# A change to a kernel

A Trainium2 kernel in raw Bass. Each change is traced through the code before it is run; then its result is given, and at the end why.

## The inputs

From the reference program:

~~~python
kernel_name = 'mk_decoder_postln_d2_seqx_r8_2d2056'
~~~

The reference program's inputs, by name, type and shape:

~~~text
x: float32 [2, 512, 128]
ctx_768: float32 [2, 77, 96]
mask_BxS_bf1: bool [2, 512]
mask_BxS2_bf1: bool [2, 77]
L0_attn_w_attn: float32 [128, 384]
L0_attn_w_proj: float32 [128, 128]
L0_xattn_Wq: float32 [128, 128]
L0_xattn_Wk: float32 [96, 128]
L0_xattn_Wv: float32 [96, 128]
L0_xattn_W_film_in: float32 [128, 256]
L0_xattn_b_film_in: float32 [256]
L0_xattn_W_film_out: float32 [128, 256]
L0_xattn_b_film_out: float32 [256]
L0_xattn_g_norm_in: float32 [128]
L0_xattn_b_norm_in: float32 [128]
L0_xattn_g_norm_out: float32 [128]
L0_xattn_b_norm_out: float32 [128]
L0_xattn_g_ffn: float32 [128]
L0_xattn_b_ffn: float32 [128]
L0_xattn_W1: float32 [128, 512]
L0_xattn_b1: float32 [512]
L0_xattn_W2: float32 [512, 128]
L0_xattn_b2: float32 [128]
L0_xattn_log_dt: float32 [128]
L0_xattn_A_re: float32 [128, 64]
L0_xattn_A_im: float32 [128, 64]
L0_xattn_C_re: float32 [128, 64]
L0_xattn_C_im: float32 [128, 64]
L0_xattn_D_skip: float32 [128]
L0_xattn_mod_gate: float32 []
L0_ffn_sim_matrix: float32 [128, 16]
L0_ffn_gates: float32 [16]
L0_ffn_q_proj: float32 [16, 128, 64]
L0_ffn_k_proj: float32 [16, 128, 64]
L0_ffn_v_proj: float32 [16, 128, 64]
L0_ffn_o_proj: float32 [16, 64, 128]
L1_attn_Wq: float32 [64, 128]
L1_attn_Wk: float32 [64, 128]
L1_attn_Wv: float32 [64, 128]
L1_attn_Qc: float32 [8, 64, 64]
L1_attn_Vc: float32 [8, 64, 128]
L1_attn_Wa_w: float32 [512, 128]
L1_attn_Wa_b: float32 [512]
L1_attn_Wo: float32 [128, 1024]
L1_attn_gamma: float32 [128]
L1_attn_beta: float32 [128]
L1_xattn_Wq: float32 [128, 128]
L1_xattn_bq: float32 [128]
L1_xattn_Wk: float32 [96, 128]
L1_xattn_bk: float32 [128]
L1_xattn_Wv: float32 [96, 128]
L1_xattn_bv: float32 [128]
L1_xattn_Wo: float32 [128, 128]
L1_xattn_bo: float32 [128]
L1_ffn_Wg: float32 [128, 16]
L1_ffn_W1: float32 [16, 128, 256]
L1_ffn_b1: float32 [16, 256]
L1_ffn_W11: float32 [16, 128, 256]
L1_ffn_b11: float32 [16, 256]
L1_ffn_W2: float32 [16, 256, 128]
L1_ffn_b2: float32 [16, 128]
L1_ffn_Ws1: float32 [128, 512]
L1_ffn_bs1: float32 [512]
L1_ffn_Ws11: float32 [128, 512]
L1_ffn_bs11: float32 [512]
L1_ffn_Ws2: float32 [512, 128]
L1_ffn_bs2: float32 [128]
~~~

## The kernel

This version passes the check below. Parts that the changes do not touch are left out, as marked.

~~~python
from contextlib import ExitStack
import numpy as np
import concourse.bass as bass
from concourse import mybir
F32 = mybir.dt.float32
BF16 = mybir.dt.bfloat16
U8 = mybir.dt.uint8
U32 = mybir.dt.uint32
ALU = mybir.AluOpType
ACT = mybir.ActivationFunctionType
AX = mybir.AxisListType
P = 128
B, T, C = 2, 512, 128
NT = B * T // P
HT = NT // B
# ... lines 16 to 44 left out
        self.ps, self.filled, self.drained, self.use = ps, filled, drained, use
# ... lines 46 to 54 left out
        self.core, self.uses = core, [0] * BANKS
# ... lines 56 to 66 left out
        self.banks = ctx.enter_context(nc.psum_tensor("banks", [P, BANKS, 512], F32))
        self.bank = [self.banks[:, k] for k in range(BANKS)]
        self.filled = [self.sem(f"bank{k}_filled") for k in range(BANKS)]
        self.drained = [self.sem(f"bank{k}_drained") for k in range(BANKS)]
        self.ring = Ring(self)
# ... lines 72 to 85 left out
    def tile(self, name, shape, dt=F32, ctx=None):
        return (ctx or self.ctx).enter_context(self.nc.sbuf_tensor(name, shape, dt))
    def resident(self, name, shape, dt=F32, ctx=None):
# ... lines 89 to 104 left out
        self.core, self.at, self.end = core, at, end
    def __call__(self, name, shape, dt=F32):
# ... lines 107 to 111 left out
    def resident(self, name, shape, dt=F32):
        self.core.tiles[name] = self(name, shape, dt)
# ... lines 114 to 116 left out
        self.core = core
# ... lines 118 to 127 left out
        self.core = core
# ... lines 129 to 137 left out
    def dve(self, dve, step, src, dst, eps=1e-5, ready=None):
# ... lines 139 to 162 left out
    def act(self, act, step):
        k = self.on_act % 2
        self.on_act += 1
        act.wait_ge(self.variance_ready, self.on_act)
        step(act.activation(self.log[:, k], self.var[:, k], ACT.Ln))
        act.activation(self.root[:, k], self.log[:, k], ACT.Exp, scale=-0.5).then_inc(self.root_ready, 1)
# ... lines 169 to 173 left out
def load_all(core, x):
    io = core.io
    plan = [("lin", "ident", None, F32, None)]
    plan += [("x", x[:, HT * b:HT * b + HT], io["x"][b].rearrange("(i p) c -> p i c", p=P)) for b in range(B)]
    plan += [("lin", n, None, F32, None) for n in ("w_attn", "head_of", "causal", "lin_w_proj")]
# ... lines 179 to 192 left out
    core.ident16, core.bias16 = (core.tile(n, [P, P], BF16) for n in ("ident16", "bias16"))
    core.size = core.tile("x_size", [P, NT + NE])
    core.gates = core.nc.dram_tensor("ea_gates", [NE, B, T], F32, kind="Internal").ap()
    core.rounded, core.w_split = core.sem("ea_operands_rounded"), core.sem("ea_weights_split")
    named = [p for p in plan if p[0] != "x"]
    for group, name, shape, dt, _ in named:
        if name in KEPT:
            core.resident(name, shape or list(io[name].shape), dt)
    core.experts_at = core.room("experts_room", EXPERTS_ROOM, core.experts)
    core.first_at = core.room("first_room", FIRST_ROOM, core.early)
    core.first = Region(core, core.first_at, core.first_at + FIRST_ROOM)
    for group, name, shape, dt, _ in named:
# ... lines 205 to 207 left out
    core.first.resident("near", [P, P, LB])
    plan = send(core, [p if p[0] == "x" else (p[0], whole(core.tiles[p[1]]), io[p[1]] if p[4] is None else p[4])
                for p in plan])
    core.to_load_first = [p for p in plan if p[0] == "ssk"]
    core.to_load = [p for p in plan if p[0] != "ssk"]
def load_waves(core, waves, experts):
    io = core.io
    core.waves_to_load = send(core, [("kernel_dft", whole(waves.resident(n, [P, LT, T])), io[n].rearrange("(l p) f -> p l f", p=P))
                for n in ("cos_lag", "sin_lag")])
    experts.resident("w_qkv", list(io["w_qkv"].shape))
    experts.resident("w_o", [P, NE // 2, P])
    core.experts_to_load = send(core, [("ea", whole(core.tiles["w_qkv"]), io["w_qkv"]),
                ("ea", whole(core.tiles["w_o"]), io["w_o"].rearrange("(j e) d c -> (e d) j c", e=2))])
def whole(tile):
    return tile[tuple(slice(None) for _ in tile.shape)]
def late(core, plan, group, name, shape=None, dt=F32, src=None):
# ... lines 224 to 227 left out
    io, plan = core.io, []
# ... lines 229 to 236 left out
    io, plan = core.io, []
# ... lines 238 to 241 left out
    core.slots = core.nc.dram_tensor("em_slots", [SLOTS * P, ROW], F32, kind="Internal").ap()
    core.results = core.nc.dram_tensor("em_results", [(2 * NT + SLOTS) * P, P], F32, kind="Internal").ap()
    core.pool_dma = [core.sem(f"em_pool_dma{n}_landed") for n in range(NT)]
# ... lines 245 to 254 left out
    for group, _, _ in plan:
        counts[group] = counts.get(group, 0) + 16
    for group, n in counts.items():
        core.loaded[group] = (core.sem(f"{group}_loaded"), n)
    return plan
def linear_attention(core, sb, kernel, x, out):
    H, D = 16, C // 16
    STRIPS, SH = 4, 4
# ... lines 263 to 269 left out
    xT = sb("lin_xT", [P, HT, P])
# ... lines 271 to 277 left out
    strip_head = sb("lin_strip_head", [P, SH])
    same_head = sb("lin_same_head", [P, 2, P])
    exp_of = sb("lin_exp_of", [P, 2, 512])
    relu_of = sb("lin_relu_of", [P, 2, 512])
    q_strip = sb("lin_q_strip", [P, 2, SH, P])
    scores = sb("lin_scores", [P, 2, STRIPS, SH, P])
    state = sb("lin_state", [P, 2, 2, P])
    den = sb("lin_den", [P, 2, P])
    yT = sb("lin_yT", [P, 2, P])
    features = []
    for b in range(B):
        lo, hi = HT * b, HT * b + HT
        features += [(f"q{b}", qT[:, lo:hi], P), (f"k{b}", kT[:, lo:hi], P),
                     (f"ks{b}0", k_rows[:, lo:lo + 2], None), (f"ks{b}1", k_rows[:, lo + 2:hi], None)]
    def order():
        out = [("features", 0), ("score", 0), ("features", 1)]
# ... lines 294 to 304 stand in the diff
    scored = core.banks[:, 0:STRIPS, :].rearrange("p r (j t) -> p r j t", j=SH)
    pads_ready = sem("pads_ready")
    elu_exp = sem("elu_exp")
    k_rows_relu = sem("k_rows_relu")
    elu_done = [sem(f"elu{b}_done") for b in range(B)]
    v_ready = sem("v_ready")
    heads_ready = sem("heads_ready")
    strip_ready = sem("strip_ready")
    scores_ready, scores_masked = sem("scores_ready"), sem("scores_masked")
    summed = sem("summed")
    state_ready = sem("state_ready")
    out_ready = sem("out_ready")
    def strip(r):
        return slice(SW * r, SW * r + SW)
    def half(b):
        return slice(HT * b, HT * b + HT)
# ... lines 321 to 324 left out
    def tensor(pe):
        core.wait_loaded(pe, "x", "lin")
# ... lines 327 to 344 left out
        def score(g):
# ... lines 346 to 352 left out
        def gather(g):
# ... lines 354 to 376 left out
            for side in range(2):
                for j in range(SH):
                    for r in range(STRIPS):
                        w = one_pad[:, strip(j)] if side else v_pad[:, g, r, strip(j)]
                        ins = pe.matmul(s.ps[strip(r), side * P:(side + 1) * P], w, scores[:, g % 2, r, j],
# ... lines 382 to 384 left out
        def project(g):
# ... lines 386 to 389 left out
        return {"features": project_features, "score": score, "gather": gather, "project": project}
    def scalar(act):
        def features_of(b):
# ... lines 393 to 397 left out
            for n in range(4 * b, 4 * b + 4):
                name, _, _ = features[n]
# ... lines 400 to 420 left out
        return {"features": features_of}
    def gpsimd(pool, step):
# ... lines 423 to 430 left out
        def features_of(b):
            for n in range(4 * b, 4 * b + 4):
                name, dst, _ = features[n]
# ... lines 434 to 451 left out
        return {"pads": pads, "strips": strips, "features": features_of}
    def vector(dve, step):
        def heads():
            core.wait_loaded(dve, "x", "lin")
# ... lines 456 to 461 left out
        def features_of(b):
            for n in range(4 * b, 4 * b + 4):
                name, dst, _ = features[n]
# ... lines 465 to 474 left out
        def mask(g):
# ... lines 476 to 478 left out
            dve.tensor_tensor(scores[:, g % 2].rearrange("p r j t -> p (r j) t"),
# ... lines 480 to 488 left out
                              same_head[:, :, :].rearrange("p a c -> p (a c)"), ALU.mult
                              ).then_inc(state_ready, 1)
        def divide(g):
            s = ring[f"y{g}"]
            s.ready(dve)
            step(dve.reciprocal(den[:, g % 2], s.ps[:, P:2 * P]))
            if g >= 2:
                ring[f"o{g - 2}"].ready(dve)
            dve.tensor_tensor(yT[:, g % 2], s.ps[:, 0:P], den[:, g % 2], ALU.mult).then_inc(s.drained, 1)
        def add(g):
            s = ring[f"o{g}"]
            s.ready(dve)
            dve.tensor_tensor(out[:, g], s.ps[:, 0:P], x[:, g], ALU.add).then_inc(s.drained, 1)
            if g % HT == HT - 1:
                s.taken(dve)
        def norm(b):
# ... lines 505 to 513 stand in the diff
K_TOP = 32
class StateSpaceKernel:
    def __init__(self, core, region):
        def sb(name, shape, dt=F32):
            return region("ssk_" + name, shape, dt)
        def sem(name):
            return core.sem("ssk_" + name)
        self.core, self.t = core, core.tiles
        self.wave = [sb(f"near_wave{n}", [P, P, LB]) for n in range(2)]
        self.angle = sb("far_angle", [P, P, LA])
        self.dt = sb("dt", [P, P])
        self.zr = sb("zr", [P, P])
        self.turn = sb("turn", [P, P])
        self.small = [sb(f"small{n}", [P, P]) for n in range(10)]
        self.round = sb("round", [P, 1])
        self.far = self.t["far"]
        self.near = self.t["near"]
# ... lines 531 to 540 left out
        self.near_done, self.far_done = core.sem("near_done"), core.sem("far_done")
        self.taps_out, self.taps_in = core.sem("taps_out"), core.sem("taps_in")
    def half(self, n):
        return slice(n * P // 2, (n + 1) * P // 2)
# ... lines 545 to 567 left out
    def near_turns(self, act, n):
        act.wait_ge(self.turn_ready, 1)
        for b in range(LB):
            act.activation(self.wave[n][:, :, b], self.turn[:, :], ACT.Identity, scale=float(b),
                           bias=self.t["ssk_phase"][:, 1 + n:2 + n]).then_inc(self.angles, 1)
    def far_turns(self, act):
        for a in range(LA):
            act.activation(self.angle[:, :, a], self.turn[:, :], ACT.Identity, scale=float(LB * a),
                           bias=self.t["ssk_phase"][:, 0:1]).then_inc(self.angles, 1)
    def wholes(self, act, which, n):
        act.wait_ge(self.round_ready, 1)
        act.wait_ge(self.angles, LB * (n + 1) if which == "near" else 2 * LB + LA)
# ... lines 580 to 592 left out
    def near_sizes_of(self, act):
        act.wait_ge(self.z_ready, 1)
        for b in range(LB):
            act.activation(self.near[:, :, b], self.zr[:, :], ACT.Exp, scale=float(b)).then_inc(self.sizes, 1)
    def far_sizes_of(self, act, lags):
        act.wait_ge(self.fractions, self.turn_of("far", 1))
        for a in lags:
            act.activation(self.far[:, :, a], self.zr[:, :], ACT.Exp, scale=float(LB * a)
# ... lines 601 to 630 left out
    def sizes_inverted(self, dve, step):
        are, aim = (self.t["modes"][:, n] for n in (0, 1))
        re, im = (self.small[n][:, :] for n in (6, 7))
        step(dve.tensor_tensor(re, are, are, ALU.mult))
        step(dve.tensor_tensor(im, aim, aim, ALU.mult))
        step(dve.tensor_tensor(re, re, im, ALU.add))
        step(dve.reciprocal(re, re))
    def weights(self, dve, step):
        are, aim = (self.t["modes"][:, n] for n in (0, 1))
        em, cm, re, nr, ni, q = (self.small[n][:, :] for n in (4, 5, 6, 8, 9, 1))
        step(dve.tensor_tensor(cm, nr, are, ALU.mult))
        step(dve.tensor_tensor(q, ni, aim, ALU.mult))
        step(dve.tensor_tensor(cm, cm, q, ALU.add))
        dve.scalar_tensor_tensor(cm, cm, 2.0, re, ALU.mult, ALU.mult).then_inc(self.weights_ready, 1)
        step(dve.tensor_tensor(em, ni, are, ALU.mult))
        step(dve.tensor_tensor(q, nr, aim, ALU.mult))
# ... lines 647 to 654 stand in the diff
            for n, weight in enumerate((self.small[5], self.small[4])):
                w = self.wave[n][:, d]
                step.mark(pool.tensor_tensor(w, w, spread(weight[:, d], 2, shape), ALU.mult))
        step.wait()
        for d in parts:
            w = [x[:, d] for x in self.wave]
            step.mark(pool.tensor_tensor(w[0], w[0], w[1], ALU.add))
        step.wait()
        pool.wait_ge(self.sizes, LB)
        for d in parts:
            pool.tensor_tensor(self.near[:, d], self.wave[0][:, d], self.near[:, d], ALU.mult).then_inc(self.near_done, 1)
# ... lines 666 to 678 stand in the diff
                                self.near[:, 32 * j + d], start=True, stop=True, skip_group_check=True)
        ins.then_inc(slot.filled, 1)
    def turn_lags(self, sp, slot, lags):
        slot.taken(sp)
        for j in range(4):
            sp.dma_start(self.scratch[:, 32 * j:32 * j + 32].rearrange("(a b) d -> a b d", b=LB),
                         lags[32 * j:32 * j + 32]).then_inc(self.taps_out, 16)
        sp.wait_ge(self.taps_out, 64)
# ... lines 687 to 693 stand in the diff
    sb, late = core.first, core.tail
    def sem(name):
        return core.sem("xa_" + name)
    ident = t["ident"]
    rows = {n: t["rows"][:, a:b] for n, (a, b) in core.rows.items()}
    bias = {n: t["cols"][:, a:b] for n, (a, b) in core.cols.items()}
    xT = sb("xa_xT", [P, HT, P])
    qT = sb("xa_qT", [P, HT, P])
    k_wide = sb("xa_k_wide", [P, B, H, G])
    v = sb("xa_v", [G, B, P])
    mask_row = sb("xa_mask_row", [1, B, G])
    text_weight = sb("xa_text_weight", [P, NT])
    ones = sb("xa_ones", [1, P])
    score = sb("xa_score", [P, 2, H, G])
    left = sb("xa_left", [P, 2, H, G])
    top = sb("xa_top", [P, 2, 4, H, 8])
    prob = sb("xa_prob", [P, 2, H, G])
    total = sb("xa_total", [P, 2, H])
    mean = sb("xa_mean", [P, NT, G])
    u = sb("xa_u", [P, NT, P])
    film_const = sb("xa_film_const", [P, 2, 2, P])
    norm_cols = sb("xa_norm_cols", [P, 2])
    b1 = sb("xa_b1_moved", [P, 4])
    for name in ("taps", "kernel_re", "kernel_im"):
        late.resident(name, [P, LT, P])
    meanT = late("xa_meanT", [G, NT, P])
    cT = late("xa_cT", [P, NT, P])
    film = late("xa_film", [P, NT, 4, P])
    part = [late(f"xa_part{n}", [P, LT, P]) for n in range(4)]
    yr, yi = part[0], part[2]
    xt = late("xa_xt", [P, NT, P])
    lags = late("xa_lags", [P, LB, HD2])
    h = late("xa_h", [P, NT, P])
    hT = late("xa_hT", [P, NT, P])
# ... lines 728 to 736 stand in the diff
    order = [("mean", 0), ("film", 0), ("forth", 0), ("back", 0), ("mean", 1), ("film", 1), ("up", 0), ("forth", 1),
             ("down", 0), ("back", 1), ("up", 1), ("down", 1)]
    plan = ["taps", "norm_cols", "b1", "kernel_re", "kernel_im"]
    for stage, b in order[:2]:
        plan += work[b][stage]
    ring.update(core.ring.plan(plan, (6, 7)))
    ring.update(core.ring.plan([n for stage, b in order[2:] for n in work[b][stage]], (3, 4, 5, 6, 0, 1, 2, 7)))
    consts_ready, ones_ready = sem("consts_ready"), sem("ones_ready")
    selected, shifted = sem("selected"), sem("shifted")
    exps = sem("exps")
    mean_ready = sem("mean_ready")
    weighed, total_ready = sem("weighed"), sem("total_ready")
    w1_ready = sem("w1_ready")
    carried_ready = sem("carried_ready")
    unit_ready, normed = sem("unit_ready"), sem("normed")
    u_ready = sem("u_ready")
# ... lines 753 to 758 left out
    def half(b):
        return slice(HT * b, HT * b + HT)
# ... lines 761 to 764 left out
    def sync(sp):
        core.kernel.turn_lags(sp, ring["taps"], lags)
    def tensor(pe):
        def consts():
            core.wait_loaded(pe, "xa")
            s = ring["keys"]
# ... lines 771 to 773 left out
            s = ring["values"]
# ... lines 775 to 780 left out
            s = ring["consts"]
            s.claim(pe)
            pe.matmul(s.ps[:, :], ones[:, :], t["film_bias"][:, :], start=True, stop=True).then_inc(s.filled, 1)
        def queries(b):
            pe.wait_ge(x_ready, HT * (b + 1))
# ... lines 786 to 794 left out
        def score(g):
            ring[f"q{g // HT}"].taken(pe)
            if g == 0:
                ring["keys"].taken(pe)
                pe.wait_ge(consts_ready, 2)
# ... lines 800 to 818 left out
        def kernel_of():
            core.wait_loaded(pe, "kernel_dft")
            pe.wait_ge(core.kernel.taps_in, 16)
# ... lines 822 to 836 left out
        def film_of(b):
            ring["values"].taken(pe)
# ... lines 839 to 895 left out
        return {"consts": consts, "queries": queries, "score": score, "taps": lambda: core.kernel.multiply(pe, ring["taps"]),
                "columns": columns_of, "kernel": kernel_of, "mean": mean_of, "film": film_of, "forth": forth,
                "back": back, "up": up_of, "down": down, "busy": lambda: keep_busy(pe, x, 8)}
    def scalar(act, step):
# ... lines 900 to 903 left out
        def values():
            move("values", v[:, :, :], lambda s: s.ps[0:G, 0:B * P])
        def queries(b):
            move(f"xT{b}", xT[:, :])
            move(f"q{b}", qT[:, :])
        def scores(g):
            if g >= 2:
                act.wait_ge(shifted, g - 1)
            move(f"s{g}", score[:, g % 2], lambda s: s.ps[:, 0:H * G].rearrange("p (h g) -> p h g", h=H))
        def exp(g):
# ... lines 914 to 928 left out
        def taps():
            move("taps", lags[:, :, :], lambda s: s.ps[:, :].rearrange("p (d b) -> p b d", b=LB))
# ... lines 931 to 946 left out
        return {"values": values, "queries": queries, "scores": scores, "exp": exp, "context": context, "turned": turned, "gelu": gelu,
                "taps": taps, "columns": columns_of, "kernel": kernel_of, "round": round_experts}
    def gpsimd(pool, step):
        def affine(b):
# ... lines 951 to 954 left out
        def shift(g):
# ... lines 956 to 959 left out
            pool.tensor_tensor(prob[:, k], score[:, k], spread(top[:, k, 0, :, 0], 2, [P, H, G]),
# ... lines 961 to 991 left out
        def move_bias(b):
            pool.wait_ge(x_ready, HT * (b + 1))
# ... lines 994 to 999 left out
        return {"affine": affine, "shift": shift, "weigh": weigh, "average": average, "scale": scale, "skip": skip, "bias": move_bias,
                "add_bias": add_bias, "split": split_experts}
    def vector(dve, step):
        def norm_in(b):
            dve.wait_ge(x_ready, HT * (b + 1))
            core.norm.dve(dve, step, x[:, half(b)], u[:, half(b)], ready=unit_ready)
        def select(g):
            k = g % 2
            ring[f"s{g}"].taken(dve)
            for r in range(K_TOP // 8):
                src = left if r else score
# ... lines 1011 to 1078 left out
        def norm_ff(b):
            core.norm.dve(dve, step, xt[:, half(b)], h[:, half(b)], ready=h_ready)
        def finish(b):
# ... lines 1082 to 1087 left out
            s.taken(dve)
            core.norm.dve(dve, step, xt[:, hb], xt[:, hb])
            step.wait()
            step(dve.tensor_tensor(xt[:, hb], xt[:, hb], spread(rows["g_out"], 1, [P, HT, P]), ALU.mult))
            dve.wait_ge(x_bias_ready, b + 1)
            step(dve.tensor_tensor(xt[:, hb], xt[:, hb], x_bias[:, hb], ALU.add))
            core.norm.dve(dve, step, xt[:, hb], out[:, hb])
            if b < B - 1:
                var, root = core.norm.last()
                step(dve.tensor_tensor(core.size[:, hb], var, root, ALU.mult))
                step.mark(dve.scalar_tensor_tensor(core.size[:, hb], core.size[:, hb], float(C), root, ALU.mult,
                                                   ALU.mult))
        def setup():
            core.wait_loaded(dve, "xa")
            s = ring["keys"]
            s.ready(dve)
# ... lines 1104 to 1110 stand in the diff
            step(dve.tensor_copy(text_weight[:, :], t["mask_text"][:, :]))
            step.mark(dve.tensor_scalar(text_weight[:, :], text_weight[:, :], 1.0 / H, None, ALU.mult))
            step.mark(dve.memset(total[:, :, :], 0.0))
            s = ring["consts"]
            s.ready(dve)
            const = s.ps[:, :].rearrange("p (o k c) -> p o k c", o=2, k=2)
            step.mark(dve.tensor_scalar(film_const[:, :, 0], const[:, :, 0], rows["mod_gate"], 1.0, ALU.mult,
                                        ALU.add))
            dve.tensor_scalar(film_const[:, :, 1], const[:, :, 1], rows["mod_gate"], None, ALU.mult
                              ).then_inc(s.drained, 1)
            s.taken(dve)
            step.wait()
        def move_b1():
            s = ring["b1"]
            s.ready(dve)
            dve.tensor_tensor(b1[:, :], s.ps[:, 0:4], bias["xa_b1"], ALU.add).then_inc(s.drained, 1)
        def begin():
            dve.memset(ones[:, :], 1.0).then_inc(ones_ready, 1)
        return {"begin": begin, "setup": setup, "norm_in": norm_in, "select": select, "invert": invert, "b1": move_b1,
                "film": film_of, "scale": scale, "multiply": multiply, "combine": combine, "modulate": modulate,
                "norm_ff": norm_ff, "finish": finish}
    return {"sync": sync, "tensor": tensor, "scalar": scalar, "gpsimd": gpsimd, "vector": vector}
def first_layers(core, x, mid, out):
    nc = core.nc
    lin_at = core.first.end - LIN_ROOM
    core.tail = Region(core, lin_at, core.first.end)
    experts = Region(core, core.experts_at, core.experts_at + EXPERTS_ROOM)
    kernel = core.kernel = StateSpaceKernel(core, experts)
    waves = Region(core, core.experts_at, core.experts_at + 2 * LT * T * 4)
    load_waves(core, waves, Region(core, waves.end, waves.end + 2 * LT * T * 4))
# ... lines 1141 to 1165 stand in the diff
            two["taps"]()
            two["columns"]()
            two["queries"](1)
            two["score"](4)
            two["kernel"]()
            two["score"](5)
            two["mean"](0)
            two["film"](0)
            two["score"](6)
            two["score"](7)
            two["forth"](0)
            two["back"](0)
            two["mean"](1)
            two["film"](1)
            two["up"](0)
            two["forth"](1)
            two["down"](0)
            two["back"](1)
            two["up"](1)
            two["down"](1)
            two["busy"]()
        @block.scalar
        def _(act):
            step = core.steps(act, "act")
            one, two = lin["scalar"](act), ssm["scalar"](act, step)
            kernel.issue_loads(act)
            load_exp_and_log(act)
            kernel.rates(act)
            kernel.small_waves(act)
            one["features"](0)
            one["features"](1)
# ... lines 1197 to 1202 stand in the diff
            kernel.near_sizes_of(act)
            kernel.load_waves(act)
            for which in ("near", "far"):
                for n in range(2):
# ... lines 1207 to 1229 stand in the diff
            two["exp"](4)
            two["scores"](6)
            two["exp"](5)
            two["scores"](7)
            two["exp"](6)
            two["round"]()
            two["exp"](7)
            core.norm.act(act, step)
            two["context"](1)
            two["turned"](0)
            two["gelu"](0)
            load_exp_and_log(act)
            core.norm.act(act, step)
            two["turned"](1)
            core.norm.act(act, step)
            two["gelu"](1)
            load_exp_and_log(act)
            for _ in range(2 * B - 1):
                core.norm.act(act, step)
            core.keep("act", step)
        @block.gpsimd
        def _(pool):
            step = core.steps(pool, "pool")
            one, two = lin["gpsimd"](pool, step), ssm["gpsimd"](pool, step)
            kernel.constants(pool)
            one["pads"]()
            for g in range(NT):
                one["strips"](g)
                if g == 1:
# ... lines 1259 to 1269 stand in the diff
                if g + 1 < NT and g + 1 != HT:
                    two["shift"](g + 1)
                two["average"](g)
                if g + 1 == HT:
                    two["shift"](HT)
                elif g == HT:
                    two["skip"](0)
            two["skip"](1)
            for b in range(B):
                two["bias"](b)
            two["add_bias"](0)
            for n in range(3):
                two["split"](n)
            two["add_bias"](1)
            core.keep("pool", step)
        @block.vector
        def _(dve):
            step = core.steps(dve, "dve")
            one, two = lin["vector"](dve, step), ssm["vector"](dve, step)
            kernel.turns(dve, step)
# ... lines 1290 to 1297 stand in the diff
                    one["mask"](g + 1)
                if g == 0:
                    kernel.sizes_inverted(dve, step)
# ... lines 1301 to 1306 stand in the diff
                    kernel.fraction(dve, "far", g - 4)
                if g:
                    one["add"](g - 1)
# ... lines 1310 to 1322 stand in the diff
            two["invert"](3)
            two["select"](4)
            two["norm_in"](1)
            two["film"](0)
            two["select"](5)
            two["invert"](4)
            two["select"](6)
            two["invert"](5)
            two["multiply"](0)
            two["combine"](0)
            two["select"](7)
            two["invert"](6)
            two["invert"](7)
            two["modulate"](0)
            two["norm_ff"](0)
            two["film"](1)
# ... lines 1339 to 1347 left out
NE, HD = 16, 64
def expert_attention(core, x, out):
    nc = core.nc
    t = core.tiles
    with ExitStack() as ctx:
        def sb(name, shape, dt=F32):
# ... lines 1354 to 1359 left out
        xT = sb("xT", [P, NT, P])
# ... lines 1361 to 1395 left out
        ring = core.ring.plan(["xT0", "size", "xT1", "logit"], range(4, BANKS))
        ring.update(core.ring.plan([f"unit{g}_{j}" for g in range(NT) for j in range(PAIRS)], range(4)))
        plan = []
# ... lines 1399 to 1403 left out
        ring.update(core.ring.plan(plan, (4, 5, 6)))
        ring.update(core.ring.plan(["gateT0", "gateT1", "out0"], (7,)))
        ring.update(core.ring.plan(["out1"], (3,)))
# ... lines 1407 to 1414 left out
        def half(b):
            return slice(HT * b, HT * b + HT)
        keep_busy = KeepBusy(core, 4)
        with nc.Block() as block:
            @block.sync
            def _(sp):
# ... lines 1421 to 1425 left out
                for b in range(B):
                    for n in range(2):
                        one = core.gates[n:NE:2, b, :]
                        sp.dma_start(wide[HD * n:HD * n + HD, :, b, :], one.partition_broadcast(HD)
                                     ).then_inc(gates_spread, 16)
            @block.tensor
            def _(pe):
# ... lines 1433 to 1454 left out
                def project(g, j):
# ... lines 1456 to 1473 left out
                def score(g):
# ... lines 1475 to 1507 left out
                for g in range(NT):
                    if g % HT == 0:
                        ring[f"xT{g // HT}"].taken(pe)
                    project(g, 0)
                    if g >= 3:
                        attend(g - 3)
                    project(g, 1)
                    project(g, 2)
                    if g >= 2:
                        score(g - 2)
                    for j in (3, 4, 5):
                        project(g, j)
                    if g >= 2:
                        turn_prob(g - 2)
                    project(g, 6)
                    if g >= 1:
                        turn_rows(g - 1)
                    project(g, 7)
# ... lines 1526 to 1538 left out
                score(NT - 2)
# ... lines 1540 to 1545 left out
                score(NT - 1)
# ... lines 1547 to 1554 left out
            def _(act):
# ... lines 1556 to 1626 left out
                for b in range(B):
                    core.norm.act(act, step)
# ... lines 1629 to 1647 left out
            def _(dve):
# ... lines 1649 to 1653 left out
                var, root = core.norm.last()
# ... lines 1655 to 1757 left out
                def finish(b):
# ... lines 1759 to 1770 left out
                    core.norm.dve(dve, step, res[:, half(b)], out[:, half(b)])
# ... lines 1772 to 1806 left out
NP = NH // 2
# ... lines 1808 to 1811 left out
def gated_attention(core, x, out):
    nc = core.nc
    t = core.tiles
    with ExitStack() as ctx:
        def sb(name, shape, dt=F32):
# ... lines 1817 to 1822 left out
        xT = sb("xT", [P, NT, P])
# ... lines 1824 to 1842 left out
        scores = two("scores", 2, NP, P)
# ... lines 1844 to 1849 left out
        plan = ["vw"]
        for b in range(B):
            plan += [f"xT{b}", f"ql{b}", f"k{b}", f"vr{b}"]
        def order():
            out = [("front", 0), ("front", 1), ("size", 0), ("size", 1), ("front", 2), ("mid", 0)]
            for g in range(NT):
                out += [("front", g + 3)] if g + 3 < NT else []
                out += [("last", g - 1)] if g >= 1 else []
                out += [("mid", g + 1)] if g + 1 < NT else []
                out += [("back", g)]
            return out + [("last", NT - 1)]
        stage_banks = {"front": ["z", "q"], "mid": ["s0", "s1", "kt"], "back": ["mix", "st"], "last": ["y"]}
        stage_banks["size"] = ["ksize"]
        for stage, g in order():
            plan += [f"{n}_{g}" for n in stage_banks[stage] if not (n == "st" and g % HT == HT - 1)]
        ring = core.ring.plan(plan, range(BANKS))
# ... lines 1866 to 1881 left out
        def half(b):
            return slice(HT * b, HT * b + HT)
        def blocks(ap):
            return ap.rearrange("p h (n c) -> p h n c", c=BLK)
        def own(n):
            return slice(HC * n, HC * n + HC)
# ... lines 1888 to 1890 left out
        with nc.Block() as block:
# ... lines 1892 to 1895 left out
            def _(pe):
# ... lines 1897 to 1932 left out
                def front(g):
                    s = ring[f"z_{g}"]
                    s.claim(pe)
                    for p in range(NP):
                        cols = slice(p * P, (p + 1) * P)
# ... lines 1938 to 1947 left out
                def mid(g):
# ... lines 1949 to 1978 left out
                def back(g):
# ... lines 1980 to 1993 left out
                    for n in range(2):
                        ins = pe.matmul(s.ps[own(n), :], v_rows[:, g], scores[:, k, n], start=first, stop=True,
# ... lines 1996 to 2015 left out
                stages = {"size": size, "front": front, "mid": mid, "back": back, "last": last}
                for stage, g in order():
                    stages[stage](g)
                keep_busy(pe, x, 3)
            @block.scalar
            def _(act):
# ... lines 2022 to 2028 left out
                for b in range(B):
                    core.norm.act(act, step)
# ... lines 2031 to 2084 left out
                def mid(g):
# ... lines 2086 to 2118 left out
                mid(0)
                for g in range(NT):
# ... lines 2121 to 2126 left out
                    if g + 1 < NT:
                        mid(g + 1)
                    back(g)
                    if g in (HT + 1, NT - 1):
                        core.norm.act(act, step)
                core.keep("act", step)
            @block.gpsimd
            def _(pool):
                step = core.steps(pool, "pool")
                pool.memset(ones[:, :], 1.0).then_inc(ones_ready, 1)
                pool.memset(scores[:, :, :, :, :], 0.0).then_inc(zeroed, 1)
# ... lines 2138 to 2163 left out
            def _(dve):
                step = core.steps(dve, "dve")
                core.wait_loaded(dve, "ga")
                for b in range(B):
                    hb = half(b)
                    core.norm.dve(dve, step, x[:, hb], xn[:, hb])
# ... lines 2170 to 2238 left out
                def mid(g):
# ... lines 2240 to 2243 left out
                    for n in range(2):
                        s = ring[f"s{n}_{g}"]
                        s.ready(dve)
                        dve.copy_predicated(scores[:, g % 2, n], t["causal_bits"][:, :, :],
# ... lines 2248 to 2286 left out
                mid(0)
                scan(2)
                for g in range(NT):
# ... lines 2290 to 2294 left out
                    if g + 1 < NT:
                        mid(g + 1)
# ... lines 2297 to 2302 left out
                    if g in (HT + 1, NT - 1):
                        hb = half(g // (NT - 1))
                        core.norm.dve(dve, step, res[:, hb], out[:, hb])
                step.wait()
                core.keep("dve", step)
def cross_attention(core, x, out):
    nc = core.nc
    t = core.tiles
    H, D = 16, C // 16
    CLAMP = 10000.0
    AHEAD = 4
    STRIPS, SH = 4, 4
    SW = P // STRIPS
    with ExitStack() as ctx:
        def sb(name, shape, dt=F32):
# ... lines 2318 to 2323 left out
        xT = sb("xT", [P, NT, P])
        qT = sb("qT", [P, NT, P])
        keys = sb("keys", [P, B, G])
# ... lines 2327 to 2339 left out
        def order():
            out = [("score", 0), ("score", 1), ("score", 2), ("turn", 0)]
            for g in range(NT):
                out += [("score", g + 3)] if g + 3 < NT else []
                out += [("turn", g + 1)] if g + 1 < NT else []
                out += [("sum", g)]
                out += [("project", g - 1)] if g else []
            return out + [("project", NT - 1)]
        stage_banks = {"score": [], "turn": ["t0", "t1", "t2", "t3"], "sum": ["o"], "project": ["w"]}
        plan = ["keys", "values", "xT0", "q0", "bias", "xT1", "q1"]
        for stage, g in order():
            plan += [f"{n}_{g}" for n in stage_banks[stage]]
        ring = core.ring.plan(plan, range(STRIPS, BANKS))
        core.slots_cleared = core.sem("slots_cleared")
# ... lines 2354 to 2360 left out
        def half(b):
            return slice(HT * b, HT * b + HT)
        def strip(r):
            return slice(SW * r, SW * r + SW)
# ... lines 2365 to 2367 left out
        with nc.Block() as block:
# ... lines 2369 to 2376 left out
            def _(pe):
                core.wait_loaded(pe, "ca")
                s = ring["keys"]
# ... lines 2380 to 2382 left out
                s = ring["values"]
# ... lines 2384 to 2388 left out
                def queries(b):
# ... lines 2390 to 2399 left out
                def score(g):
# ... lines 2401 to 2417 left out
                def total(g):
                    s = ring[f"o_{g}"]
                    s.claim(pe)
                    if g == 0:
                        pe.wait_ge(ones_ready, 1)
                        ring["values"].taken(pe)
# ... lines 2424 to 2433 left out
                def project(g):
# ... lines 2435 to 2438 left out
                queries(0)
# ... lines 2440 to 2443 left out
                queries(1)
                stages = {"score": score, "turn": turn, "sum": total, "project": project}
                for stage, g in order():
                    stages[stage](g)
                keep_busy(pe, x, 4)
            @block.scalar
            def _(act):
# ... lines 2451 to 2460 left out
                def exp(g):
# ... lines 2462 to 2470 left out
                for g in range(2):
                    exp(g)
                turn(0)
                exp(2)
                for g in range(NT):
                    if g + 1 < NT:
                        turn(g + 1)
                    if g + 3 < NT:
                        exp(g + 3)
                    if g == HT:
                        core.norm.act(act, step)
                core.norm.act(act, step)
# ... lines 2483 to 2508 left out
            def _(dve):
# ... lines 2510 to 2513 left out
                s = ring["keys"]
                s.ready(dve)
                dve.tensor_scalar(keys[:, :, :].rearrange("p b g -> p (b g)"), s.ps[:, 0:B * G], bias["bk"],
                                  float(D) ** -0.5, ALU.add, ALU.mult).then_inc(s.drained, 1)
                s.taken(dve)
                for b in range(B):
                    dve.tensor_tensor(k_strip[:, b], spread(keys[:, b], 1, [P, SH, G]),
                                      spread(strip_head[:, :], 2, [P, SH, G]), ALU.mult).then_inc(strips_ready, 1)
                def values():
                    s = ring["values"]
# ... lines 2524 to 2551 left out
                def add(g):
# ... lines 2553 to 2555 left out
                    if g % HT == HT - 1:
                        s.taken(dve)
                        hb = half(g // HT)
                        core.norm.dve(dve, step, res[:, hb], out[:, hb])
# ... lines 2560 to 2563 left out
                values()
# ... lines 2565 to 2580 left out
EM_LOADS = [slice(e, e + 6) for e in range(0, NU, 6)]
# ... lines 2582 to 2587 left out
def expert_mlp(core, x, out):
    nc = core.nc
    t = core.tiles
    with ExitStack() as ctx:
        def sb(name, shape, dt=F32):
# ... lines 2593 to 2600 left out
        xT = sb("xT", [P, NT, P])
# ... lines 2602 to 2611 left out
        begin = sb("begin", [P, NE])
# ... lines 2613 to 2642 left out
        plan = []
# ... lines 2644 to 2655 left out
        ring = core.ring.plan(plan, range(BANKS))
# ... lines 2657 to 2663 left out
        weighed, out_ready = sem("weighed"), sem("out_ready")
# ... lines 2665 to 2668 left out
        def half(b):
            return slice(HT * b, HT * b + HT)
# ... lines 2671 to 2682 left out
        with nc.Block() as block:
            @block.sync
            def _(sp):
# ... lines 2686 to 2696 left out
                for b in range(B):
                    sp.wait_ge(out_ready, HT * (b + 1))
# ... lines 2699 to 2815 left out
            def _(act):
# ... lines 2817 to 2872 left out
                for _ in range(B):
                    core.norm.act(act, step)
# ... lines 2875 to 2906 left out
            def _(dve):
# ... lines 2908 to 2956 left out
                step(dve.tensor_tensor(begin[:, :], end[:, :], tiles[:, :], ALU.subtract))
                step(dve.scalar_tensor_tensor(run[:, :, :], spread(begin[:, :], 2, [P, NE, NT]), float(P), run[:, :, :],
# ... lines 2959 to 2995 left out
                def gather(name, b):
# ... lines 2997 to 3002 left out
                gather("y_0", 0)
# ... lines 3004 to 3031 left out
                for b in range(B):
                    gather(f"b2{b}", b)
                ring["b21"].taken(dve)
                gather("y_1", 1)
# ... lines 3036 to 3044 left out
                core.norm.dve(dve, step, acc[:, half(0)], out[:, half(0)], ready=out_ready)
# ... lines 3046 to 3048 left out
                core.norm.dve(dve, step, acc[:, half(1)], out[:, half(1)], ready=out_ready)
# ... lines 3050 to 3063 left out
    for n, _ in names:
# ... lines 3065 to 3067 left out
def program(nc, io, out):
    with ExitStack() as ctx:
        core = Core(nc, ctx, io)
        core.result, core.stored = out, core.sem("stored")
        core.norm = Norm(core)
        core.rows, core.cols = places(ROWS, ROW_SIZE, P), places(COLS, COL_SIZE, 1)
        x = [core.tile(f"x{n}", [P, NT, P]) for n in range(2)]
        core.experts = ctx.enter_context(ExitStack())
        core.early = ctx.enter_context(ExitStack())
# ... lines 3077 to 3079 left out
        core.late = ctx.enter_context(ExitStack())
# ... lines 3081 to 3090 left out
        with nc.Block() as block:
            @block.sync
            def _(sp):
                for sem, n in core.loaded.values():
                    sp.wait_ge(sem, n)
def lay_out(inputs):
# ... lines 3097 to 3111 left out
    a["lag_a"] = np.tile(np.arange(LA, dtype=np.float32) * LB, (P, 1))
    a["lag_b"] = np.tile(np.arange(LB, dtype=np.float32), (P, 1))
# ... lines 3114 to 3150 left out
def kernel(**inputs):
# ... lines 3152 to 3163 left out
~~~

## The check

Each version is built for the chip and then run in the instruction-level simulator with its race detector on. The run must end, and the outputs must be finite and agree with the reference within bounds. A version can fail by a data race, a semaphore race, a deadlock, NaN or inf, wrong values, a read of memory that it has not written, or a refusal by the build. The simulator fills memory that was never written with NaN and refuses most reads of bytes that still belong to an earlier tile.

## Change 1, to the kernel above

~~~diff
--- before.py
+++ after.py
@@ -294,11 +294,16 @@
         for g in range(NT):
             out += [("score", g + 1)] if g + 1 < NT else []
             out += [("gather", g)]
+            out += [("consts", 0)] if g == 0 else []
             out += [("project", g - 1)] if g else []
         return out + [("project", NT - 1)]
-    stage_banks = {"features": ["xT", "q", "k", "ks0", "ks1"], "score": [], "gather": ["y"], "project": ["o"]}
+    stage_banks = {"features": ["xT", "q", "k", "ks0", "ks1"], "score": [], "gather": ["y"], "project": ["o"],
+                   "consts": ["keys", "values", "consts"]}
     plan = []
     for stage, g in order():
+        if stage == "consts":
+            plan += stage_banks[stage]
+            continue
         plan += [f"{n[:2]}{g}{n[2:]}" if stage == "features" else f"{n}{g}" for n in stage_banks[stage]]
     ring = core.ring.plan(plan, range(STRIPS, BANKS - 1))
     running = core.bank[BANKS - 1][:, 0:2 * P]
@@ -505,9 +510,11 @@
             core.norm.dve(dve, step, out[:, half(b)], out[:, half(b)], ready=out_ready)
         return {"heads": heads, "features": features_of, "mask": mask, "carry": carry, "divide": divide, "add": add,
                 "norm": norm}
-    return {"tensor": tensor, "scalar": scalar, "gpsimd": gpsimd, "vector": vector, "order": order, "ready": out_ready}
+    return {"tensor": tensor, "scalar": scalar, "gpsimd": gpsimd, "vector": vector, "order": order, "ready": out_ready,
+            "ring": ring}
 NMODE, HD2, G = 64, 32, 77
 LA, LB = 32, 16
+NEAR_PARTS, FAR_PARTS = 16, 32
 LT = T // P
 ROUND = 12582912.0
 SELECTED = -3.3e38
@@ -647,8 +654,8 @@
         step(dve.tensor_tensor(em, em, q, ALU.subtract))
         dve.scalar_tensor_tensor(em, em, 2.0, re, ALU.mult, ALU.mult).then_inc(self.weights_ready, 1)
     def near_product(self, pool, step):
-        parts = [slice(32 * j, 32 * j + 32) for j in range(4)]
-        shape = [P, 32, LB]
+        parts = [slice(8 * j, 8 * j + 8) for j in range(NEAR_PARTS)]
+        shape = [P, 8, LB]
         pool.wait_ge(self.weights_ready, 2)
         pool.wait_ge(self.sines, self.turn_of("near", 1))
         for d in parts:
@@ -666,13 +673,13 @@
     def far_product(self, pool):
         pool.wait_ge(self.sines, self.turn_of("far", 1))
         pool.wait_ge(self.sizes, LB + LA)
-        for j in range(8):
-            d = slice(16 * j, 16 * j + 16)
+        for j in range(FAR_PARTS):
+            d = slice(4 * j, 4 * j + 4)
             pool.tensor_tensor(self.far[:, d], self.angle[:, d], self.far[:, d], ALU.mult).then_inc(self.far_done, 1)
     def multiply(self, pe, slot):
         slot.claim(pe)
-        pe.wait_ge(self.near_done, 4)
-        pe.wait_ge(self.far_done, 8)
+        pe.wait_ge(self.near_done, NEAR_PARTS)
+        pe.wait_ge(self.far_done, FAR_PARTS)
         for d in range(P // 4):
             for j in range(4):
                 ins = pe.matmul(slot.ps[32 * j:32 * j + LA, d * LB:(d + 1) * LB], self.far[:, 32 * j + d],
@@ -687,7 +694,7 @@
         sp.dma_start(self.t["taps"][:, :, :], self.scratch.rearrange("(l p) d -> p l d", p=P)
                      ).then_inc(self.taps_in, 16)
         sp.wait_ge(self.taps_in, 16)
-def cross_attention_ssm(core, x, x_ready, out):
+def cross_attention_ssm(core, x, x_ready, early_ring, out):
     nc = core.nc
     t = core.tiles
     H = 4
@@ -728,9 +735,10 @@
     x_bias = late("xa_x_bias", [P, NT, P])
     w1 = late("xa_w1_scaled", [P, 4 * P])
     up = t["far"][:, :, :].rearrange("p a b -> p (a b)").rearrange("p (j g t) -> p j g t", j=4, g=NT)
-    plan = ["keys", "values", "consts", "xT0", "q0"] + [f"s{g}" for g in range(HT)]
+    plan = ["xT0", "q0"] + [f"s{g}" for g in range(HT)]
     plan += ["xT1", "q1"] + [f"s{g}" for g in range(HT, NT)]
     ring = core.ring.plan(plan, range(6))
+    ring.update({name: early_ring[name] for name in ("keys", "values", "consts")})
     work = {b: {"mean": [f"meanT{b}"], "film": [f"c{b}"] + [f"film{g}" for g in range(HT * b, HT * b + HT)],
                 "forth": [f"xr{b}", f"xi{b}"], "back": [f"y{b}"],
                 "up": [f"hT{b}"] + [f"up{b}{j}" for j in range(4)], "down": [f"down{b}"]} for b in range(B)}
@@ -1104,7 +1112,7 @@
             for b in range(B):
                 dve.tensor_tensor(k_wide[:, b], spread(s.ps[:, b * G:(b + 1) * G], 1, [P, H, G]),
                                   spread(t["head4_of"][:, :], 2, [P, H, G]), ALU.mult
-                                  ).then_inc(consts_ready if b else s.drained, 1)
+                                  ).then_inc(s.drained if b else consts_ready, 1)
             step(dve.tensor_copy(mask_row[:, :, :], t["mask_ctx"][0:1, :, :]))
             dve.tensor_scalar(mask_row[:, :, :], mask_row[:, :, :], 1.0, -VERY_LOW, ALU.subtract,
                               ALU.mult).then_inc(consts_ready, 1)
@@ -1141,25 +1149,27 @@
     high_and_low = Region(core, core.experts_at, waves.end)
     core.w_high, core.w_low = (high_and_low(f"w_qkv_{n}", [P, NE // 2, 3 * HD], F32R) for n in ("high", "low"))
     lin = linear_attention(core, Region(core, lin_at, core.first.end), kernel, x, mid)
-    ssm = cross_attention_ssm(core, mid, lin["ready"], out)
+    ssm = cross_attention_ssm(core, mid, lin["ready"], lin["ring"], out)
     assert core.first.at <= lin_at
     with nc.Block() as block:
         @block.sync
         def _(sp):
             core.issue_loads(sp)
-            sp.wait_ge(kernel.near_done, 4)
+            sp.wait_ge(kernel.near_done, NEAR_PARTS)
             for group, dst, src in core.waves_to_load:
                 sp.dma_start(dst, src).then_inc(core.loaded[group][0], 16)
             ssm["sync"](sp)
-            sp.wait_ge(kernel.far_done, 8)
+            sp.wait_ge(kernel.far_done, FAR_PARTS)
             for group, dst, src in core.experts_to_load:
                 sp.dma_start(dst, src).then_inc(core.loaded[group][0], 16)
         @block.tensor
         def _(pe):
             one, two = lin["tensor"](pe), ssm["tensor"](pe)
             for stage, g in lin["order"]():
-                one[stage](g)
-            two["consts"]()
+                if stage == "consts":
+                    two["consts"]()
+                else:
+                    one[stage](g)
             two["queries"](0)
             for g in range(HT):
                 two["score"](g)
@@ -1197,6 +1207,8 @@
             for n in range(2):
                 kernel.near_turns(act, n)
                 kernel.wholes(act, "near", n)
+                if n == 0:
+                    two["values"]()
             kernel.far_turns(act)
             for n in range(2):
                 kernel.wholes(act, "far", n)
@@ -1207,23 +1219,23 @@
                     kernel.sine(act, which, n)
             load_exp_and_log(act)
             kernel.far_sizes_of(act, range(LA))
-            for _ in range(3):
+            for _ in range(2):
                 core.norm.act(act, step)
-            two["values"]()
             two["queries"](0)
             two["scores"](0)
             two["scores"](1)
+            two["exp"](0)
+            two["scores"](2)
             two["taps"]()
             two["columns"]()
-            two["queries"](1)
-            two["exp"](0)
-            two["scores"](2)
             two["exp"](1)
             two["scores"](3)
+            two["queries"](1)
+            core.norm.act(act, step)
             two["exp"](2)
             two["scores"](4)
+            two["exp"](3)
             two["kernel"]()
-            two["exp"](3)
             two["scores"](5)
             two["context"](0)
             core.norm.act(act, step)
@@ -1259,11 +1271,12 @@
                     one["features"](1)
             kernel.near_product(pool, step)
             kernel.far_product(pool)
-            two["affine"](0)
             two["shift"](0)
             for g in range(NT):
                 two["weigh"](g)
-                if g == HT:
+                if g == 3:
+                    two["affine"](0)
+                elif g == HT:
                     two["scale"](0)
                 elif g == HT + 1:
                     two["affine"](1)
@@ -1290,8 +1303,8 @@
             one["heads"]()
             kernel.steps_to_weights(dve, step)
             one["features"](0)
+            two["begin"]()
             one["mask"](0)
-            two["begin"]()
             for g in range(NT):
                 one["carry"](g)
                 if g + 1 < NT:
@@ -1301,6 +1314,8 @@
                 elif g == 1:
                     kernel.weights(dve, step)
                 one["divide"](g)
+                if g == 0:
+                    two["setup"]()
                 if g in (1, 2):
                     kernel.fraction(dve, "near", g - 1)
                 elif g in (4, 5):
@@ -1310,13 +1325,12 @@
             one["add"](NT - 1)
             for b in range(B):
                 one["norm"](b)
-            two["setup"]()
-            two["norm_in"](0)
             two["select"](0)
             two["select"](1)
             two["invert"](0)
             two["select"](2)
             two["invert"](1)
+            two["norm_in"](0)
             two["select"](3)
             two["invert"](2)
             two["b1"]()
~~~

### Trace

1. The hunks in order.
- `order()` gains `("consts", 0)` after `gather(0)`. The lin ring plan gains keys, values and consts, in banks 4..6.
- lin returns its ring. New constants are NEAR_PARTS=16 and FAR_PARTS=32.
- `near_product` has 16 slices of 8 columns, and `far_product` 32 slices of 4. `multiply` waits for 16 and 32.
- The ssm plan loses three names on banks 0..5 and takes them from `early_ring`.
- The k_wide increments swap between `s.drained` and `consts_ready`.
- The sync waits become 16 and 32. PE runs consts inside the lin order.
- ACT runs `values` after the first near wholes, two norms instead of three, and a new order of exp, scores, taps, queries(1) and norm.
- Pool moves `affine(0)` to g == 3.
- DVE moves `begin` before `mask(0)`, `setup` after `divide(0)`, and `norm_in(0)` after `invert(1)`.

2. Slices. Near: 8·15..8·15+8 ends at 128, and the shape [P,8,LB] fits `weight[:, d]`. Far: 4·31+4 = 128. Increments total 16 and 32, matching both PE and sync waits. Each step's marks come before `step.wait()`, so every add still follows both products. No printed wait keeps 4 or 8. This closes on `range(FAR_PARTS)`.

3. Lin bank sequence over 4,5,6: xT0 4, q0 5, k0 6, ks00 4, ks01 5, xT1 6, q1 4, k1 5, ks10 6, ks11 4, y0 5, keys 6, values 4, consts 5, y1 6, o0 4, y2 5, o1 6, y3 4. Three names are inserted over three banks, so y1 onwards keep their old banks. Does plan order equal PE claim order? PE iterates the same `order()`: score(1), gather(0), consts, score(2), gather(1), project(0). `tensor.consts` claims keys, values, consts in that order. It matches.

4. Can PE stall in consts? Keys needs ks10 drained, values needs ks11, consts needs y0, which `divide(0)` drains. DVE reaches `divide(0)` after carry(0) and mask(1); mask(1) needs score(1), which PE issues before consts. `ones_ready` comes from `begin`, now earlier. The xa loads are not in the wave or expert lists held behind near_done and far_done; the exact list is left out. DVE `setup` then waits for keys and consts, both coming without any later DVE work. PE's y1 claim waits for keys drained, which setup gives before carry(1). No cycle on DVE.

5. Values is drained by ACT, and o0 (bank 4) claims behind it. What precedes `two["values"]()` on ACT, from features(0) on? features(0), features(1), near_turns(0) waiting `turn_ready` from `kernel.turns` at the DVE start, and wholes near 0 waiting `round_ready` and `angles`. The body of wholes is partly left out. DVE's first near fraction runs at g == 1, after divide(1). A values call after near 1 could have depended on that fraction; this one lies before it. PE can fill values without ACT progress beyond features. Closed by `if n == 0:`.

6. Destinations. k_wide, v, mask_row, text_weight, total and film_const come from `sb = core.first`. Lin work tiles start at `lin_at`, and `assert core.first.at <= lin_at` keeps these below them. Early writes therefore do not hit live lin tiles. `late` tiles such as lags overlay the lin room: ACT writes lags after its second norm, whose variance follows DVE `add(NT-1)`. Lin tiles are dead by then.

7. k_wide. Now b=0 increments `consts_ready` and b=1 increments `s.drained`; mask_row makes consts_ready 2. PE `score(0)` does `ring["keys"].taken(pe)` and waits consts_ready 2. Both halves and mask_row are covered. The bank is released only after its last read, which matters now that y1 soon overwrites bank 6. With the old order y1 could have raced the b=1 read; the swap closes that.

8. ssm banks: xT0 0, q0 1, s0 2, s1 3, s2 4, s3 5, xT1 0, q1 1, s4 2, s5 3, s6 4, s7 5. Banks 0..3 held lin scores outside the ring. Is the last mask read over before xT0? PE has passed gather(7), which reads the masked scores in SBUF, so mask(7) must precede it; its wait line is left out, but bank 0 also had an immediate ssm claimant before. Banks 4 and 5 go through ring claims. The later plan starts 3,4,5: xr0 waits s5, xi0 waits s6, y0 waits s7, if `forth` and `back` claim in plan order. ACT scores(6) needs shifted 5, from shift(4) at Pool g=3, and scores(7) needs shift(5), from select(5). DVE issues select(5) before multiply(0). Neither needs forth(0) or back(0) output, so no cycle appears.

9. The norm order. DVE norms are norm(0), norm(1), norm_in(0); ACT serves two, then one after queries(1). Before the third, ACT runs queries(0), scores 0,1, exp 0, scores 2, taps, columns, exp 1, scores 3, queries(1). DVE before norm_in(0) runs select 0,1, invert 0, select 2, invert 1.
- scores(2) needs shifted 1, from select(0).
- exp(1) and scores(3) need shift(1), which follows weigh(0), needing exp(0).
- taps needs PE multiply, which waits products that Pool issues before shift(0).
- select(3), which follows norm_in(0), needs scores(3), already issued.
No ACT entry before the norm needs DVE work after norm_in(0).

10. Does columns need b1? DVE `b1` follows norm_in(0). PE plan 6,7: taps 6, norm_cols 7, b1 6, kernel_re 7, kernel_im 6. On PE, only kernel_im waits for b1 drained, and PE kernel comes after queries(1). ACT queries(1) is thus served first. ACT exp(3) before kernel needs shift(3), from select(3) and Pool g=2, which need exp(2) and invert(1); none waits for the kernel.

11. qT and xT are single buffers for both halves. ACT writes qT for b=1 only after q1 is filled, and PE fills q1 after score(3). The Trainium skill's tensor page says matmuls start and complete in program order, so the old qT reads are over.

12. Pool `affine(0)` at g=3 needs unit_ready from norm_in(0). DVE has issued that before select(3), which weigh(3) already depends on. Pool's scale(0) is at g=4, still after affine(0). Shift(4) follows affine and average(3), and select(4) does not need it. `total` is zeroed in setup before select(0), hence before exp(0) through the shift chain. The zeroing is now earlier, with no printed reader or writer between.

13. Late `taken` waits on keys and values in reused banks: later drains only raise the counts after PE itself has passed those claims. `ring["values"].taken(pe)` in film is therefore already met, and no other increment can stand in for the ACT one, because o0 was claimed behind it.

14. The riskiest new access is the early reuse of bank 6 by y1 after keys, closed by `.then_inc(s.drained if b else consts_ready, 1)`. The likeliest hang was values on ACT, closed by its place before the second near wholes. No fault follows from the printed lines; the remaining risk lies in omitted wait lines. The forecast is a pass.

Verdict before the run: it passes the check (chance of passing: 84 in 100).

### Result

The version passed the check. It also gave the right result on a Trainium2 chip.

## Why change 1 passed

A near version failed with a data race:

~~~text
PsumBankConflict: PSUM bank conflict (core 0): Activation READ(banks) and the earlier PE WRITE(banks) both use PSUM bank 4, partitions 0-31, and nothing orders them: the earlier instruction is PE instruction #362 and engine Activation is only synchronized with PE instructions through #352.
Prior Instruction I-657 :  PE Matmult wait:S[bank4_drained]>=10 out=[dt.float32@banks_set+2048:[[4096, 128], [1, 308]]] in=[dt.float32@xa_k_wide_111_set:[[616, 128], [1, 308]], dt.float32@xa_qT_110_set+256:[[512, 128], [1, 128]]] start_tensor_calc=True stop_tensor_calc=False tile_size=(128, 128) tile_position=(0, 0) 
[cut]
~~~

From that version to this one:

~~~diff
--- before.py
+++ after.py
@@ -739,5 +739,5 @@
     plan += ["xT1", "q1"] + [f"s{g}" for g in range(HT, NT)]
     ring = core.ring.plan(plan, range(6))
-    ring.update(early_ring)
+    ring.update({name: early_ring[name] for name in ("keys", "values", "consts")})
     work = {b: {"mean": [f"meanT{b}"], "film": [f"c{b}"] + [f"film{g}" for g in range(HT * b, HT * b + HT)],
                 "forth": [f"xr{b}", f"xi{b}"], "back": [f"y{b}"],
~~~

The easiest place to break this change is the merging of two name tables. Both plans contain `xT0`, `q0`, `xT1` and `q1`. `ring.update({name: early_ring[name] for name in ("keys", "values", "consts")})` imports only three names, so `move(f"xT{b}", ...)` and the PE query stages keep the slots planned on banks 0 and 1.

The near version had `ring.update(early_ring)`, which replaced those four with the linear-attention slots: `xT0` and `q1` in bank 4, `q0` in bank 5, `xT1` in bank 6. Their fill and drain counts were passed long ago, so waits on them order nothing.

The message fits. The PE instruction reads `xa_k_wide` and `qT` at offset 256, writes 308 columns (4·77) and waits `bank4_drained>=10`. That is `s2`: ten linear-ring uses of bank 4 precede it (xT0, ks00, q1, ks11, values, o0, y3, o3, y6, o6). The Activation read of bank 4 is likely `move("xT0")` through the stale slot; the message does not name it.

The deciding rule comes from the code: a slot's waits protect its own use of the bank, not a later one. The message supplies the checker's demand for an order between the two accesses. The PSUM skill page calls for guarding by bank × quadrant.

The trace in hindsight. The forecast was right. Steps 3, 4 and 7 carried it: the inserted names keep plan order equal to claim order, and keys is drained only after the b=1 read. The trace never asked whether imported names collide with `xT0`, `q0`, `xT1` and `q1`; step 8 placed them in banks 0 and 1 without naming the filter that keeps them there. Step 5 rested on the partly omitted body of `wholes`, step 4 on the omitted load list, and step 8 on the omitted mask wait. The passing run settles those doubts for this version, including hangs, and the chip run gave the right result.

To carry over. When one stage's slot table is merged into another's, list the names in both and check that none the later stage uses is replaced by a slot whose counts are already met.
